# Reordering work inside the software-pipelined pass of a fused linear-attention and expert-attention kernel: output finish, residual add, norm inverse, key/value staging, and two dropped queue waits

A Trainium2 kernel in raw Bass, reviewed for correctness before it was run.

## The reference

~~~python
import numpy as np
import jax
import jax.numpy as jnp
def _softmax(x, axis=-1):
    return jax.nn.softmax(x, axis=axis)
def _gelu(x):
    return jax.nn.gelu(x, approximate=True)
def _silu(x):
    return jax.nn.silu(x)
def _sigmoid(x):
    return jax.nn.sigmoid(x)
def _layernorm(x, axis=-1, eps=1e-05):
    m = jnp.mean(x, axis=axis, keepdims=True)
    v = jnp.var(x, axis=axis, keepdims=True)
    return (x - m) / jnp.sqrt(v + eps)
def _scatter_add(tgt, idx, src, axis=0):
    return tgt.at[idx].add(src)
def _segment_sum(src, seg, n):
    return jax.ops.segment_sum(src, seg, n)
kernel_name = 'mk_prb_d1_jaxref_r8_46eddd'
def setup_inputs(seed: int=0):
    np.random.seed(seed)
    _w = jnp.asarray
    def _L0_attn_setup():
        import jax, jax.numpy as jnp
        import numpy as np
        NUM_HEADS = 16
        EMBED_DIM = 128
        def _linear_attention(x, Wq, bq, Wk, bk, Wv, bv, Wo, bo):
            B, S, D = x.shape
            H = NUM_HEADS
            hd = D // H
            v = (x @ Wv + bv).reshape(B, S, H, hd)
            q = (x @ Wq + bq).reshape(B, S, H, hd)
            k = (x @ Wk + bk).reshape(B, S, H, hd)
            q = jax.nn.elu(q) + 1.0
            k = jax.nn.elu(k) + 1.0
            qT = q.transpose(1, 0, 2, 3)
            kT = k.transpose(1, 0, 2, 3)
            vT = v.transpose(1, 0, 2, 3)
            s0 = jnp.zeros((B, H, hd, hd), dtype=x.dtype)
            z0 = jnp.zeros((B, H, hd), dtype=x.dtype)
            def step(carry, qkv):
                s, z = carry
                q_i, k_i, v_i = qkv
                s = s + jnp.einsum('bhd,bhm->bhdm', k_i, v_i)
                z = z + k_i
                qs = jnp.einsum('bhd,bhdm->bhm', q_i, s)
                qz = jnp.einsum('bhd,bhd->bh', q_i, z)[..., None]
                return ((s, z), qs / (qz + 1e-06))
            (_, _), values = jax.lax.scan(step, (s0, z0), (qT, kT, vT))
            values = values.transpose(1, 0, 2, 3).reshape(B, S, D)
            return values @ Wo + bo
        key = jax.random.key(seed)
        ks = jax.random.split(key, 6)
        B, S, D = (4, 256, EMBED_DIM)
        sc = 1.0 / np.sqrt(D)
        return {'x': jax.random.normal(ks[0], (B, S, D), dtype=jnp.float32), 'mask': jnp.ones((B, S), dtype=jnp.int32), 'Wq': jax.random.normal(ks[1], (D, D), dtype=jnp.float32) * sc, 'bq': jnp.zeros((D,), dtype=jnp.float32), 'Wk': jax.random.normal(ks[2], (D, D), dtype=jnp.float32) * sc, 'bk': jnp.zeros((D,), dtype=jnp.float32), 'Wv': jax.random.normal(ks[3], (D, D), dtype=jnp.float32) * sc, 'bv': jnp.zeros((D,), dtype=jnp.float32), 'Wo': jax.random.normal(ks[4], (D, D), dtype=jnp.float32) * sc, 'bo': jnp.zeros((D,), dtype=jnp.float32)}
    _L0_attn_in = _L0_attn_setup()
    def _L0_ffn_setup():
        import jax, jax.numpy as jnp
        import numpy as np
        HIDDEN = 128
        HEAD_DIM = 64
        N_EXPERTS = 16
        MIN_EXPERTS = 2
        B, T = (4, 256)
        def _normalize(x, axis):
            n = jnp.sqrt(jnp.sum(x * x, axis=axis, keepdims=True))
            return x / jnp.maximum(n, 1e-12)
        def _ste(x):
            hard = jax.lax.stop_gradient((x > 0).astype(x.dtype))
            return hard + x - jax.lax.stop_gradient(x)
        def _gating(hidden_states, sim_matrix, gates):
            b, t, c = hidden_states.shape
            flat = hidden_states.reshape(b * t, c)
            logits = _normalize(flat, -1) @ _normalize(sim_matrix, 0) - jax.nn.sigmoid(gates)
            gated = jax.nn.relu(logits)
            mask = _ste(gated)
            inactive = jnp.sum(mask, axis=1) == 0
            _, fb_idx = jax.lax.top_k(logits, MIN_EXPERTS)
            fb = jnp.zeros_like(mask).at[jnp.arange(b * t)[:, None], fb_idx].set(1.0)
            fb_applied = inactive[:, None] & (fb > 0)
            mask = jnp.where(fb_applied, 1.0, mask)
            masked_logits = jnp.where(mask > 0, gated, -jnp.inf)
            return jax.nn.softmax(masked_logits, axis=-1).reshape(b, t, -1)
        key = jax.random.key(seed)
        ks = jax.random.split(key, 6)
        xav_qkv = float(np.sqrt(6.0 / (HIDDEN + HEAD_DIM)))
        return {'hidden_states': jax.random.normal(ks[0], (B, T, HIDDEN), dtype=jnp.float32), 'sim_matrix': jax.random.normal(ks[1], (HIDDEN, N_EXPERTS), dtype=jnp.float32), 'gates': jnp.zeros((N_EXPERTS,), dtype=jnp.float32), 'q_proj': jax.random.uniform(ks[2], (N_EXPERTS, HIDDEN, HEAD_DIM), jnp.float32, -xav_qkv, xav_qkv), 'k_proj': jax.random.uniform(ks[3], (N_EXPERTS, HIDDEN, HEAD_DIM), jnp.float32, -xav_qkv, xav_qkv), 'v_proj': jax.random.uniform(ks[4], (N_EXPERTS, HIDDEN, HEAD_DIM), jnp.float32, -xav_qkv, xav_qkv), 'o_proj': jax.random.uniform(ks[5], (N_EXPERTS, HEAD_DIM, HIDDEN), jnp.float32, -xav_qkv, xav_qkv)}
    _L0_ffn_in = _L0_ffn_setup()
    _d = {'L0_attn_x': _L0_attn_in['x'], 'L0_attn_mask': _L0_attn_in['mask'], 'L0_attn_Wq': _L0_attn_in['Wq'], 'L0_attn_bq': _L0_attn_in['bq'], 'L0_attn_Wk': _L0_attn_in['Wk'], 'L0_attn_bk': _L0_attn_in['bk'], 'L0_attn_Wv': _L0_attn_in['Wv'], 'L0_attn_bv': _L0_attn_in['bv'], 'L0_attn_Wo': _L0_attn_in['Wo'], 'L0_attn_bo': _L0_attn_in['bo'], 'L0_ffn_sim_matrix': _L0_ffn_in['sim_matrix'], 'L0_ffn_gates': _L0_ffn_in['gates'], 'L0_ffn_q_proj': _L0_ffn_in['q_proj'], 'L0_ffn_k_proj': _L0_ffn_in['k_proj'], 'L0_ffn_v_proj': _L0_ffn_in['v_proj'], 'L0_ffn_o_proj': _L0_ffn_in['o_proj']}
    _x0 = _d['L0_attn_x']
    _d['L0_attn_x'] = jax.random.normal(jax.random.fold_in(jax.random.key(seed), 1), (8, 512, 128), dtype=_x0.dtype)
    del _x0
    return _d
def reference(L0_attn_x, L0_attn_mask, L0_attn_Wq, L0_attn_bq, L0_attn_Wk, L0_attn_bk, L0_attn_Wv, L0_attn_bv, L0_attn_Wo, L0_attn_bo, L0_ffn_sim_matrix, L0_ffn_gates, L0_ffn_q_proj, L0_ffn_k_proj, L0_ffn_v_proj, L0_ffn_o_proj):
    def _L0_attn_ref(x, mask, Wq, bq, Wk, bk, Wv, bv, Wo, bo):
        import jax, jax.numpy as jnp
        import numpy as np
        NUM_HEADS = 16
        EMBED_DIM = 128
        def _linear_attention(x, Wq, bq, Wk, bk, Wv, bv, Wo, bo):
            B, S, D = x.shape
            H = NUM_HEADS
            hd = D // H
            v = (x @ Wv + bv).reshape(B, S, H, hd)
            q = (x @ Wq + bq).reshape(B, S, H, hd)
            k = (x @ Wk + bk).reshape(B, S, H, hd)
            q = jax.nn.elu(q) + 1.0
            k = jax.nn.elu(k) + 1.0
            qT = q.transpose(1, 0, 2, 3)
            kT = k.transpose(1, 0, 2, 3)
            vT = v.transpose(1, 0, 2, 3)
            s0 = jnp.zeros((B, H, hd, hd), dtype=x.dtype)
            z0 = jnp.zeros((B, H, hd), dtype=x.dtype)
            def step(carry, qkv):
                s, z = carry
                q_i, k_i, v_i = qkv
                s = s + jnp.einsum('bhd,bhm->bhdm', k_i, v_i)
                z = z + k_i
                qs = jnp.einsum('bhd,bhdm->bhm', q_i, s)
                qz = jnp.einsum('bhd,bhd->bh', q_i, z)[..., None]
                return ((s, z), qs / (qz + 1e-06))
            (_, _), values = jax.lax.scan(step, (s0, z0), (qT, kT, vT))
            values = values.transpose(1, 0, 2, 3).reshape(B, S, D)
            return values @ Wo + bo
        return _linear_attention(x, Wq, bq, Wk, bk, Wv, bv, Wo, bo)
    def _L0_ffn_ref(hidden_states, sim_matrix, gates, q_proj, k_proj, v_proj, o_proj):
        import jax, jax.numpy as jnp
        import numpy as np
        HIDDEN = 128
        HEAD_DIM = 64
        N_EXPERTS = 16
        MIN_EXPERTS = 2
        B, T = (4, 256)
        def _normalize(x, axis):
            n = jnp.sqrt(jnp.sum(x * x, axis=axis, keepdims=True))
            return x / jnp.maximum(n, 1e-12)
        def _ste(x):
            hard = jax.lax.stop_gradient((x > 0).astype(x.dtype))
            return hard + x - jax.lax.stop_gradient(x)
        def _gating(hidden_states, sim_matrix, gates):
            b, t, c = hidden_states.shape
            flat = hidden_states.reshape(b * t, c)
            logits = _normalize(flat, -1) @ _normalize(sim_matrix, 0) - jax.nn.sigmoid(gates)
            gated = jax.nn.relu(logits)
            mask = _ste(gated)
            inactive = jnp.sum(mask, axis=1) == 0
            _, fb_idx = jax.lax.top_k(logits, MIN_EXPERTS)
            fb = jnp.zeros_like(mask).at[jnp.arange(b * t)[:, None], fb_idx].set(1.0)
            fb_applied = inactive[:, None] & (fb > 0)
            mask = jnp.where(fb_applied, 1.0, mask)
            masked_logits = jnp.where(mask > 0, gated, -jnp.inf)
            return jax.nn.softmax(masked_logits, axis=-1).reshape(b, t, -1)
        b, t, c = hidden_states.shape
        rw = _gating(hidden_states, sim_matrix, gates)
        q = jnp.einsum('bte,bted->btd', rw, jnp.einsum('btc,ecd->bted', hidden_states, q_proj))
        k = jnp.einsum('bte,bted->btd', rw, jnp.einsum('btc,ecd->bted', hidden_states, k_proj))
        v = jnp.einsum('bte,bted->btd', rw, jnp.einsum('btc,ecd->bted', hidden_states, v_proj))
        scale = 1.0 / jnp.sqrt(jnp.asarray(HEAD_DIM, dtype=q.dtype))
        scores = jnp.einsum('bqd,bkd->bqk', q, k) * scale
        causal = jnp.tril(jnp.ones((t, t), dtype=bool))
        scores = jnp.where(causal, scores, -jnp.inf)
        attn = jnp.einsum('bqk,bkd->bqd', jax.nn.softmax(scores, axis=-1), v)
        mixed = attn[:, :, None, :] * rw[..., None]
        return jnp.einsum('bted,edc->btc', mixed, o_proj)
    x = L0_attn_x
    xn = _layernorm(x, axis=-1)
    x = x + _L0_attn_ref(xn, L0_attn_mask, L0_attn_Wq, L0_attn_bq, L0_attn_Wk, L0_attn_bk, L0_attn_Wv, L0_attn_bv, L0_attn_Wo, L0_attn_bo) + _L0_ffn_ref(xn, L0_ffn_sim_matrix, L0_ffn_gates, L0_ffn_q_proj, L0_ffn_k_proj, L0_ffn_v_proj, L0_ffn_o_proj)
    return x
_drawn_inputs = setup_inputs
def setup_inputs(seed=0):
    import zlib
    import numpy as np
    out = dict(_drawn_inputs(seed))
    spreads = {'L0_attn_bq': (0.0, 0.8),
     'L0_attn_bk': (0.0, 0.8),
     'L0_attn_bv': (0.0, 0.1),
     'L0_attn_bo': (0.0, 0.1),
     'L0_ffn_gates': (0.0, 0.1)}
    factors = {'L0_attn_Wq': 2.892}
    for name, (base, spread) in spreads.items():
        noise = np.random.default_rng([zlib.crc32(name.encode()), seed]).standard_normal(out[name].shape)
        drawn = base * np.exp(spread * noise) if base else spread * noise
        out[name] = jnp.asarray(drawn.astype(out[name].dtype))
    for name, factor in factors.items():
        out[name] = (out[name] * factor).astype(out[name].dtype)
    return out
~~~

## The kernel before

This version passed the check below.

Parts that the change does not touch are left out, as marked.

~~~python
from contextlib import ExitStack
import concourse.bass as bass
from concourse import mybir
F32 = mybir.dt.float32
F16 = mybir.dt.float16
BF16 = mybir.dt.bfloat16
ALU = mybir.AluOpType
ACT = mybir.ActivationFunctionType
AX = mybir.AxisListType
P = 128
BIG = 1.0e30
LN_EPS = 1e-5
NORM_EPS = 1e-12
DEN_EPS = 1e-6
def due(count):
    return not isinstance(count, int) or count > 0
class Chain:
    def __init__(self, engine, semaphore, per_pass, index):
        self.engine, self.semaphore, self.n = engine, semaphore, 0
        self.per_pass, self.index = per_pass, index
    def step(self, instruction):
        self.n += 1
# ... lines 23 to 26 left out
def build(nc, x_in, wq_in, bq_in, wk_in, bk_in, wv_in, bv_in, wo_in, bo_in,
          sim_in, gates_in, eq_in, ek_in, ev_in, eo_in, out):
    B, T, D = x_in.shape
    E, _, HD = eq_in.shape
    NT = T // P
    C = 32
    CT = P // C
    NC = T // C
    H, M = 16, 8
    G = 4
    S4 = H // G
    M1 = M + 1
    VW = H * M1
    W3 = 3 * HD
    PAIRS = E // 2
    STACKS = 16 * 3 * CT
    W3_PARTS = 4
    YN = NT * PAIRS
    TMP = 4
    DB = 3
    ND = NC // DB
    SCALE = float(HD) ** -0.5
    assert D == P and H * M == D and NC == 16 and ND * DB == NC - 1
    ctx = ExitStack()
    with ctx:
        def sb(name, shape, dt=F32):
            return ctx.enter_context(nc.sbuf_tensor(name, shape, dt))
        def sem(name):
            return ctx.enter_context(nc.semaphore(name))
# ... lines 56 to 142 left out
        y_ps = [ctx.enter_context(nc.psum_tensor(f"y_ps{n}", [P, 2, 256], F32)) for n in range(2)]
        out_ps = ctx.enter_context(nc.psum_tensor("out_ps", [P, NT, D], F32))
        g_ps = [ctx.enter_context(nc.psum_tensor(f"g_ps{n}", [P, 512], F32)) for n in range(5)]
# ... lines 146 to 202 left out
        k_tok_ready = sem("k_tok_ready")
        kv_high_ready = sem("kv_high_ready")
        kv_low_ready = sem("kv_low_ready")
        kv_stacked = sem("kv_stacked")
        score_ready = sem("score_ready")
        score_masked = sem("score_masked")
        d_ready = sem("d_ready")
        d_masked = sem("d_masked")
        state_ready = sem("state_ready")
# ... lines 212 to 253 left out
        def _(sp):
            sp.dma_start(x[:, :, :], x_of(0)).then_inc(x_loaded, 16)
            sp.dma_start(sim[:, :], sim_in).then_inc(gate_loaded, 16)
            sp.dma_start(gates[:, :], gates_in.partition_broadcast(P)).then_inc(gate_loaded, 16)
            for n, w in enumerate((eq_in, ek_in, ev_in)):
                sp.dma_start(stage[:, :, n * HD:(n + 1) * HD],
                             w.rearrange("e c d -> c e d")).then_inc(experts_loaded, 16)
            sp.dma_start(eo[:, :, :], eo_in.rearrange("(p u) d c -> (u d) p c", u=2))\
              .then_inc(out_w_loaded, 16)
            sp.dma_start(wo[:, :], wo_in).then_inc(out_w_loaded, 16)
            sp.dma_start(bo_row[:, :], bo_in.partition_broadcast(P)).then_inc(out_w_loaded, 16)
            def spread_values(first, last):
                for s in range(first, last):
                    for j in range(CT):
                        sp.dma_start(v_blocks[C * s:C * s + C, j:NC:CT, s, :, :],
                                     v_ones[C * j:C * j + C, :, s, :, :]).then_inc(v_spread, 16)
            def body(b, attn, norm):
                if norm:
                    sp.wait_ge(xn_ready, (b + 1) * NT)
                    sp.dma_start(x[:, :, :], x_of(b + 1)).then_inc(x_loaded, 16)
                if attn:
                    if due(b - 1):
                        sp.wait_ge(res_ready, b - 1)
                    sp.dma_start(x_res[:, :, :], x_of(b - 1)).then_inc(xr_loaded, 16)
                if due(b * NT):
                    sp.wait_ge(la_ready, b * NT)
                if isinstance(b, int) and b == 0:
                    sp.wait_ge(blocks_zero, 1)
                sp.wait_ge(v_ready, b + 1)
                spread_values(0, 1)
                if due(b * ND):
                    sp.wait_ge(d_ready, b * ND)
                sp.wait_ge(kv_high_ready, 2 * (b + 1))
                sp.wait_ge(kv_low_ready, 2 * (b + 1))
                for r, pair in enumerate((slice(1, 3), slice(0, 3, 2), slice(1, 4, 2))):
                    for j in range(CT):
                        sp.dma_start(kv_stack[C * r:C * r + C, j, :, :, :],
                                     kv_parts[C * j:C * j + C, :, pair, :]).then_inc(kv_stacked, 16)
                spread_values(1, S4)
                if attn:
                    if due(b):
                        sp.wait_ge(out_ready, b)
                    sp.dma_start(out_of(b - 1), out_sb[:, :, :]).then_inc(out_stored, 16)
            passes(body)(sp)
            sp.wait_ge(res_ready, B - 1)
            sp.dma_start(x_res[:, :, :], x_of(B - 1)).then_inc(xr_loaded, 16)
            sp.wait_ge(out_ready, B)
            sp.dma_start(out_of(B - 1), out_sb[:, :, :]).then_inc(out_stored, 16)
            sp.wait_ge(out_stored, 16 * B)
        @block.gpsimd
        def _(pool):
            g = nc.gpsimd
            g.memset(ident[:, :], 0.0).then_inc(filled, 1)
            g.memset(ones[:, :], 1.0)
            g.memset(half[:, :], 0.5)
            g.memset(half16[:, :], 0.5)
            g.memset(neg_half[:, :], -0.5).then_inc(filled, 1)
            pool.wait_ge(filled, 2)
            g.affine_select(out=ident[:, :], in_=ident[:, :], compare_op=ALU.not_equal,
                            fill=1.0, base=0, pattern=[[-1, P]], channel_multiplier=1)\
             .then_inc(ident_ready, 1)
# ... lines 315 to 319 left out
            def norm_powers_2(n):
                pool.wait_ge(norm_sq_ready, n + 1)
                g.tensor_tensor(nrm[:, 2, :], nrm[:, 1, :], half[:, :], ALU.pow).then_inc(norm_ready, 1)
            def residual(a):
                pool.wait_ge(xr_loaded, (a + 1) * 16)
                if due(a):
# ... lines 326 to 330 left out
            ADDS = 3
            def y_add(b, first, last):
                for n in range(first, last):
                    i, p = n // PAIRS, n % PAIRS
                    if p % 2 == 0 or p == 1:
                        continue
                    count = i * ADDS + (p - 3) // 2
# ... lines 338 to 342 left out
            def y_finish(b, i):
# ... lines 344 to 356 left out
                g.tensor_tensor(qkv[:, i, :, :, :], odd, even, ALU.add).then_inc(qkv_ready, 1)
            def place_k(b):
                pool.wait_ge(k_ready, b + 1)
                if due(b * NT):
                    pool.wait_ge(score_ready, b * NT)
                for s in range(2, S4):
                    g.tensor_tensor(k_places[:, :, s, :], k_t[:, :].rearrange("p (c t) -> p c t", t=C),
                                    place_mask[:, s:s + 1].unsqueeze(2).broadcast_to([P, NC, C]), ALU.mult)\
                     .then_inc(k_places_ready, 1)
            def state_add(b, first, last):
                for c in range(first, last):
                    pool.wait_ge(d_masked, b * ND + c // DB + 1)
                    if c == 0:
                        if due(b * NT):
# ... lines 371 to 393 left out
                    rows = slice(C * s, C * s + C)
                    consts.step(g.affine_select(out=place_mask[rows, :], in_=place_mask[rows, :],
                                                compare_op=ALU.is_ge, fill=0.0, base=base,
                                                pattern=[[-side * M, S4]], channel_multiplier=side))
            g.memset(pair_sel[:, :, :, :], 0.0).then_inc(places_ready, 1)
            g.memset(v_blocks[:, :, :, :, :], 0.0).then_inc(blocks_zero, 1)
            consts.step(g.tensor_copy(ident_bf[:, :], ident[:, :]))
            consts.step(g.affine_select(out=future_bf[:, :], in_=future_bf[:, :], compare_op=ALU.is_ge,
                                        fill=-BIG, base=0, pattern=[[-1, P]], channel_multiplier=1))
            for s in range(S4):
                rows = slice(C * s, C * s + C)
                consts.step(g.affine_select(out=past[rows, :], in_=past[rows, :], compare_op=ALU.is_ge,
                                            fill=0.0, base=0, pattern=[[1, C]], channel_multiplier=-1))
            view = block_mask[:, :].rearrange("p (s g m) -> p s g m", s=S4, g=G)
            for side, base in ((1, 0), (-1, M - 1)):
                consts.step(g.affine_select(out=view, in_=view, compare_op=ALU.is_ge, fill=0.0, base=base,
                                            pattern=[[-side * M, S4], [-side * M * S4, G], [0, M1]],
                                            channel_multiplier=side))
            pool.wait_ge(places_ready, 1)
            for part in range(3):
                consts.step(g.affine_select(out=pair_sel[:, :, :, :], in_=pair_sel[:, :, :, :],
                                            compare_op=ALU.not_equal, fill=1.0, base=-E * part,
                                            pattern=[[-2, PAIRS], [-1, 2], [0, HD]],
                                            channel_multiplier=1))
            consts.end()
            g.memset(y_sum[:, 0, 0, 0:1], 0.0).then_inc(const_ready, 1)
            def body(b, attn, norm):
                place_k(b)
                y_add(b, 0, 8)
                if attn:
                    residual(b - 1)
                y_add(b, 8, 14)
                if norm:
                    norm_powers_1(b + 1)
                y_add(b, 14, 16)
                state_add(b, 0, 3)
                y_add(b, 16, 18)
                state_add(b, 3, 6)
                state_add(b, 6, 8)
                if norm:
                    norm_powers_2(b + 1)
                state_add(b, 8, 10)
                y_add(b, 18, 20)
                state_add(b, 10, 12)
                y_add(b, 20, 22)
                state_add(b, 12, 15)
                y_add(b, 22, 24)
                y_finish(b, 0)
                y_add(b, 24, 28)
                y_finish(b, 1)
                y_add(b, 28, 30)
                y_finish(b, 2)
                y_add(b, 30, 32)
                y_finish(b, 3)
            passes(body)(pool)
            residual(B - 1)
        @block.scalar
        def _(act):
            a_ = nc.scalar
            act.dma_start(lin_w[:, 0, :], wq_in).then_inc(lin_loaded, 16)
            act.dma_start(lin_w[:, 1, :], wk_in).then_inc(lin_loaded, 16)
            act.dma_start(wv_raw[:, :], wv_in).then_inc(lin_loaded, 16)
            act.dma_start(bqk[:, 0:1], bq_in.rearrange("(p a) -> p a", a=1)).then_inc(lin_loaded, 16)
            act.dma_start(bqk[:, 1:2], bk_in.rearrange("(p a) -> p a", a=1)).then_inc(lin_loaded, 16)
            act.dma_start(bv_raw[:, :], bv_in.partition_broadcast(P)).then_inc(lin_loaded, 16)
            act.wait_ge(gate_loaded, 16 * 2)
            a_.activation(sig[:, 0, :], gates[:, :], ACT.Exp, scale=-1.0).then_inc(gates_exp, 1)
            def xt_high(n):
                act.wait_ge(xt_ready, n + 1)
                if due(n):
                    act.wait_ge(xt_moved, n)
                if due(n):
                    act.wait_ge(logits_ready, n)
                a_.activation(next_hi, g_ps[4][:, :], ACT.Copy).then_inc(xt_hi_ready, 1)
            def gate_exp(n):
                act.wait_ge(gate_arg_ready, n + 1)
# ... lines 470 to 497 left out
            def group_q(b, first, last):
# ... lines 499 to 501 left out
                for g in range(first, last):
                    rows = slice(C * g, C * g + C)
                    a_.activation(q_groups[rows, :, g, :],
                                  q_t[rows, :].rearrange("p (c t) -> p c t", t=C), ACT.Copy)\
                      .then_inc(q_groups_ready, 1)
            def kv_high(b):
                act.wait_ge(v_ready, b + 1)
                if due(b * STACKS):
                    act.wait_ge(kv_stacked, b * STACKS)
                a_.activation(kv_parts[:, :, 2, :], v_ones[:, :, :, :, :].rearrange("p i s g m -> p i (s g m)"),
                              ACT.Copy).then_inc(kv_high_ready, 1)
                act.wait_ge(k_tok_ready, b + 1)
                a_.activation(kv_parts[:, :, 1, 0:D], g_ps[2][:, :].rearrange("p (i f) -> p i f", f=D), ACT.Copy)\
                 .then_inc(kv_high_ready, 1)
            def soft_exp(a, i):
                act.wait_ge(neg_max_ready, a * NT + i + 1)
# ... lines 518 to 540 left out
                    act.wait_ge(mixed_ready, a * PAIRS)
                a_.activation(attn_t[:, :], g_ps[0][:, :], ACT.Copy).then_inc(attn_t_ready, 1)
                act.wait_ge(rwo_tr_ready, a + 1)
                if due(a):
                    act.wait_ge(rwb_ready, a * PAIRS)
                a_.activation(rwo_t[:, :], g_ps[1].bitcast(BF16)[:, 0:T], ACT.Copy)\
                  .then_inc(rwo_t_ready, 1)
            def val_out(b):
                act.wait_ge(val_tr_ready, b + 1)
                if due(b):
                    act.wait_ge(wo_added, b)
                a_.activation(val_t[:, :], g_ps[2][:, :], ACT.Copy).then_inc(val_t_ready, 1)
            xt_high(0)
            act.wait_ge(experts_loaded, 16 * 3)
            for n in range(W3_PARTS):
                part = slice(n * E // W3_PARTS, (n + 1) * E // W3_PARTS)
                a_.activation(w3_hi[:, part, :], stage[:, part, :], ACT.Copy).then_inc(w3_hi_ready, 1)
            gate_exp(0)
            act.wait_ge(lin_loaded, 16 * 6)
            act.wait_ge(zeros_ready, 1)
            def body(b, attn, norm):
                elu_pieces(b)
                y_scale(b, 0, 2)
                if attn:
                    qk_high(b - 1)
                y_scale(b, 2, 4)
                group_q(b, 0, 2)
                y_scale(b, 4, 6)
                group_q(b, 2, 4)
                kv_high(b)
                if attn:
                    soft_exp(b - 1, 0)
                    soft_exp(b - 1, 1)
                y_scale(b, 6, 8)
                if attn:
                    soft_exp(b - 1, 2)
                y_scale(b, 8, 10)
                if attn:
                    soft_exp(b - 1, 3)
                y_scale(b, 10, 12)
                if attn:
                    probs_out(b - 1, 0)
                y_scale(b, 12, 14)
                if attn:
                    probs_out(b - 1, 1)
                    probs_out(b - 1, 2)
                y_scale(b, 14, 16)
                if attn:
                    probs_out(b - 1, 3)
                y_scale(b, 16, 18)
                if attn:
                    attn_out(b - 1)
                y_scale(b, 18, 20)
                if norm:
                    xt_high(b + 1)
                y_scale(b, 20, 26)
                if norm:
                    gate_exp(b + 1)
                y_scale(b, 26, 30)
                val_out(b)
                y_scale(b, 30, 32)
# ... lines 602 to 608 left out
            attn_out(a)
        @block.vector
        def _(dve):
            v = nc.vector
            def row_stats(n, first, last):
                dve.wait_ge(x_loaded, (n + 1) * 16)
                for i in range(first, last):
                    v.bn_stats(stats[:, i, :], x[:, i, :]).then_inc(row_stats_ready, 1)
            def variance(n):
                st = Chain(dve, stats_step, STATS, n)
                dve.wait_ge(row_stats_ready, (n + 1) * NT)
                v.memset(wait_pad[:, :], 0.0)
                for i in range(NT):
                    last = v.bn_aggr(mv[:, i, :], stats[:, i, :])
                st.step(last)
                v.tensor_scalar(var_eps[:, :], mv[:, :, 1], LN_EPS, None, ALU.add).then_inc(var_ready, 1)
                return st
            def normalise(n, st):
                dve.wait_ge(rstd_ready, n + 1)
                st.step(v.tensor_tensor(nrm[:, 0, :], mv[:, :, 1], rstd[:, :], ALU.mult))
                st.step(v.tensor_tensor(nrm[:, 4, :], nrm[:, 0, :], rstd[:, :], ALU.mult))
                v.tensor_scalar(nrm[:, 1, :], nrm[:, 4, :], float(D), None, ALU.mult)\
                 .then_inc(norm_sq_ready, 1)
                if due(n):
                    dve.wait_ge(xt_ready, n)
                for i in range(NT):
                    v.tensor_scalar(xn[:, i, :], x[:, i, :], mv[:, i, 0:1], rstd[:, i:i + 1],
                                    ALU.subtract, ALU.mult).then_inc(xn_ready, 1)
                dve.wait_ge(norm_ready, n + 1)
                st.step(v.tensor_scalar(nrm[:, 0, :], nrm[:, 2, :], NORM_EPS, None, ALU.max))
                st.step(v.reciprocal(nrm[:, 3, :], nrm[:, 0, :]))
                st.end()
            STATS = 5
            def xt_low(n):
                dve.wait_ge(xt_hi_ready, n + 1)
                v.tensor_tensor(next_lo, g_ps[4][:, :], next_hi, ALU.subtract).then_inc(xt_lo_ready, 1)
            def xt_move(n):
                dve.wait_ge(xt_lo_ready, n + 1)
                if due(n * YN // 2):
                    dve.wait_ge(y_ready[0], n * YN // 2)
                if due(n * YN // 2):
                    dve.wait_ge(y_ready[1], n * YN // 2)
                v.tensor_copy(xt_now[:, :, :], xt_next[:, :, :]).then_inc(xt_moved, 1)
            GATES = 19
            def over_e(t):
                return t.unsqueeze(2).broadcast_to([P, NT, E])
            def over_i(t):
                return t.unsqueeze(1).broadcast_to([P, NT, E])
            top, top_relu, top_rank, second, second_rank, idle, total, inv = \
                (gmax[:, k, :] for k in range(8))
            logits = logit[:, 1, :, :]
            below, ranked, first, rest, below2, ranked2, both, fallback, active, weight = \
                (gate_sb[:, k, :, :] for k in range(10))
            def gate_logits(n):
                st = Chain(dve, gate_step, GATES, n)
                dve.wait_ge(logits_ready, n + 1)
                v.tensor_tensor(logit[:, 0, :, :], g_ps[2][:, 0:NT * E].rearrange("p (i e) -> p i e", e=E),
# ... lines 666 to 701 left out
            def gate_weights(n):
# ... lines 703 to 706 left out
                v.tensor_tensor(rw[:, :, :], weight, over_e(inv), ALU.mult).then_inc(rw_ready, 1)
            def y_add(b, first, last):
                for n in range(first, last):
                    i, p = n // PAIRS, n % PAIRS
# ... lines 711 to 739 left out
            def elu(b, first, last):
                for n in range(first, last):
# ... lines 742 to 753 left out
                    v.scalar_tensor_tensor(out=dst[:, :], in0=elu_e[:, n, :], scalar=1.0, in1=elu_r[:, n, :],
                                           op0=ALU.min, op1=ALU.add).then_inc(ready, 1)
            def place_k(b):
                dve.wait_ge(k_ready, b + 1)
                if due(b * NT):
# ... lines 759 to 762 left out
            def mask_scores(b, i):
# ... lines 764 to 766 left out
                v.tensor_tensor(scores[:, i, :].rearrange("p (a q) -> p a q", q=C),
                                g_ps[3 + i % 2][:, :].rearrange("p (a q) -> p a q", q=C),
                                past[:, :].unsqueeze(1).broadcast_to([P, CT * G, C]), ALU.mult)\
                 .then_inc(score_masked, 1)
            def kv_low(b):
                dve.wait_ge(kv_high_ready, 2 * b + 1)
                v.tensor_tensor(kv_parts[:, :, 3, :], v_ones[:, :, :, :, :].rearrange("p i s g m -> p i (s g m)"),
                                kv_parts[:, :, 2, :], ALU.subtract).then_inc(kv_low_ready, 1)
                dve.wait_ge(kv_high_ready, 2 * b + 2)
                v.tensor_tensor(kv_parts[:, :, 0, 0:D], g_ps[2][:, :].rearrange("p (i f) -> p i f", f=D),
                                kv_parts[:, :, 1, 0:D], ALU.subtract).then_inc(kv_low_ready, 1)
            def mask_states(b, n):
                dve.wait_ge(d_ready, b * ND + n + 1)
                if due(b * (NC - 1)):
                    dve.wait_ge(state_ready, b * (NC - 1))
# ... lines 782 to 823 left out
                st.step(v.tensor_tensor(rwo[:, 1, :, :], rwo[:, 0, :, :], rwo_parts[:, :, 0:E], ALU.subtract))
                st.step(v.tensor_copy(rwo_parts[:, :, E:2 * E], rwo[:, 1, :, :]))
                v.tensor_tensor(rwo_parts[:, :, 2 * E:3 * E], rwo[:, 1, :, :], rwo_parts[:, :, E:2 * E],
                                ALU.subtract).then_inc(rwo_ready, 1)
                st.end()
            def mix(a, p):
                dve.wait_ge(rwb_ready, a * PAIRS + p + 1)
                dve.wait_ge(attn_t_ready, a + 1)
                if due(a * PAIRS + max(p - 1, 0)):
                    dve.wait_ge(pair_added, a * PAIRS + max(p - 1, 0))
                v.tensor_tensor(mixed[:, p % 2, :], g_ps[p % 2][:, :], attn_t[:, :], ALU.mult)\
                 .then_inc(mixed_ready, 1)
            def finish(a):
                dve.wait_ge(pair_added, (a + 1) * PAIRS)
                dve.wait_ge(res_ready, a + 1)
                if due(a * 16):
                    dve.wait_ge(out_stored, a * 16)
                v.tensor_tensor(out_sb[:, :, :], out_ps[:, :, :], res[:, :, :], ALU.add)\
                 .then_inc(out_ready, 1)
            v.memset(kv_stack[3 * C:P, :, :, :, :], 0.0)
            v.memset(kv_parts[:, :, 0:2, D:VW], 0.0)
            v.memset(rwo_parts[:, :, :], 0.0)
            row_stats(0, 0, NT)
            st = variance(0)
            dve.wait_ge(gate_loaded, 16 * 2)
            consts = Chain(dve, dve_const_step, 10, 0)
            consts.step(v.tensor_tensor(sim_sq[:, :], sim[:, :], sim[:, :], ALU.mult))
            normalise(0, st)
            dve.wait_ge(sim_norm, 1)
            v.tensor_copy(sim_r[:, 0, :], g_ps[0][:, 0:E]).then_inc(sim_norm_read, 1)
            dve.wait_ge(gates_exp, 1)
            consts.step(v.tensor_scalar(sig[:, 1, :], sig[:, 0, :], 1.0, None, ALU.add))
            consts.step(v.reciprocal(sigmoid[:, :], sig[:, 1, :]))
            v.memset(q_groups[:, :, :, :], 0.0).then_inc(zeros_ready, 1)
            dve.wait_ge(sim_root, 1)
            consts.step(v.tensor_scalar(sim_r[:, 2, :], sim_r[:, 1, :], NORM_EPS, None, ALU.max))
            consts.step(v.reciprocal(sim_r[:, 3, :], sim_r[:, 2, :]))
            consts.step(v.tensor_tensor(sim_r[:, 0, :], sim[:, :], sim_r[:, 3, :], ALU.mult))
            consts.step(v.tensor_copy(sim_hi[:, :], sim_r[:, 0, :]))
            v.tensor_tensor(sim_lo[:, :], sim_r[:, 0, :], sim_hi[:, :], ALU.subtract).then_inc(sim_ready, 1)
            xt_low(0)
            xt_move(0)
            gate = gate_logits(0)
            dve.wait_ge(lin_loaded, 16 * 6)
            by_place = "p (g s m) -> p s g m"
            v.tensor_copy(bv_row[:, :].rearrange("p (s g m) -> p s g m", g=G, m=M),
                          bv_raw[:, :].rearrange(by_place, g=G, m=M))
            consts.step(v.tensor_copy(lin_w[:, 2, :].rearrange("p (s g m) -> p s g m", g=G, m=M),
                                      wv_raw[:, :].rearrange(by_place, g=G, m=M)))
            consts.step(v.tensor_copy(lin_hi[:, :, :], lin_w[:, :, :]))
            v.tensor_tensor(lin_lo[:, :, :], lin_w[:, :, :], lin_hi[:, :, :], ALU.subtract)\
             .then_inc(lin_ready, 1)
            dve.wait_ge(rank_ready, 1)
            gate_first(gate)
            def w3_low(n):
                part = slice(n * E // W3_PARTS, (n + 1) * E // W3_PARTS)
                dve.wait_ge(w3_hi_ready, n + 1)
                v.tensor_tensor(w3_lo[:, part, :], stage[:, part, :], w3_hi[:, part, :], ALU.subtract)\
                 .then_inc(w3_ready, 1)
            w3_low(0)
            gate_second(gate)
            gate_active(0, gate)
            gate_weights(0)
            dve.wait_ge(places_ready, 1)
            consts.step(v.memset(wait_pad[:, :], 0.0))
            consts.end()
            def body(b, attn, norm):
                elu(b, 0, 1)
                y_add(b, 0, 2)
                if isinstance(b, int) and b == 0:
                    w3_low(1)
                elu(b, 1, 2)
                if isinstance(b, int) and b == 0:
                    for n in range(2, W3_PARTS):
                        w3_low(n)
                if attn and (not isinstance(b, int) or b > 1):
                    finish(b - 2)
                y_add(b, 2, 4)
                if attn:
                    qk_low(b - 1)
                values(b)
                y_add(b, 4, 6)
                place_k(b)
                kv_low(b)
                if attn:
                    row_max(b - 1, 0)
                    row_max(b - 1, 1)
                y_add(b, 6, 8)
                if attn:
                    row_max(b - 1, 2)
                if isinstance(b, int) and b == 0:
                    dve.wait_ge(const_ready, 1)
                mask_scores(b, 0)
                y_add(b, 8, 10)
                mask_scores(b, 1)
                if norm:
                    row_stats(b + 1, 0, 2)
                if attn:
                    row_max(b - 1, 3)
                y_add(b, 10, 12)
                mask_scores(b, 2)
                if norm:
                    row_stats(b + 1, 2, NT)
                y_add(b, 12, 14)
                mask_scores(b, 3)
                if norm:
                    st = variance(b + 1)
                y_add(b, 14, 16)
                mask_states(b, 0)
                mask_states(b, 1)
                if attn:
                    output_weights(b - 1)
                y_add(b, 16, 18)
                mask_states(b, 2)
                mask_states(b, 3)
                if norm:
                    normalise(b + 1, st)
                mask_states(b, 4)
                y_add(b, 18, 20)
                if norm:
                    xt_low(b + 1)
                if attn:
                    mix(b - 1, 0)
                    mix(b - 1, 1)
                y_add(b, 20, 22)
                if attn:
                    mix(b - 1, 2)
                if norm:
                    gate = gate_logits(b + 1)
                la_values(b, 0)
                y_add(b, 22, 24)
                if norm:
                    gate_first(gate)
                if attn:
                    mix(b - 1, 3)
                y_add(b, 24, 26)
                if norm:
                    gate_second(gate)
                if attn:
                    mix(b - 1, 4)
                la_values(b, 1)
                y_add(b, 26, 28)
                if attn:
                    mix(b - 1, 5)
                y_add(b, 28, 30)
                if attn:
                    mix(b - 1, 6)
                    mix(b - 1, 7)
                if norm:
                    xt_move(b + 1)
                y_add(b, 30, 32)
                keep_weights(b)
                if norm:
                    gate_active(b + 1, gate)
                if norm:
                    gate_weights(b + 1)
            passes(body)(dve)
            a = B - 1
            finish(a - 1)
            qk_low(a)
            for i in range(NT):
                row_max(a, i)
            output_weights(a)
            for p in range(PAIRS):
                mix(a, p)
            finish(a)
        @block.tensor
        def _(pe):
            t_ = nc.tensor
            def product(dst, lhs, rhs, done=None, start=True):
# ... lines 994 to 996 left out
                last = t_.matmul(dst, ll, rh, start=False, stop=True)
                if done is not None:
                    last.then_inc(done, 1)
            pe.wait_ge(ident_ready, 1)
# ... lines 1001 to 1011 left out
            def gate_logits(n):
                pe.wait_ge(xt_lo_ready, n + 1)
                if due(n * ND):
                    pe.wait_ge(d_masked, n * ND)
                for i in range(NT):
                    product(g_ps[2][:, i * E:(i + 1) * E], (tile(next_hi, i), tile(next_lo, i)),
                            (sim_hi[:, :], sim_lo[:, :]), logits_ready if i == NT - 1 else None)
            def y_pairs(b, first, last):
                for n in range(first, last):
# ... lines 1021 to 1027 left out
                    cols = slice(2 * p, 2 * p + 2)
                    if isinstance(b, int) and b == 0 and i == 0:
                        pe.wait_ge(w3_ready, p * W3_PARTS // PAIRS + 1)
                    product(y_view[n % 2], (tile(xt_hi, i), tile(xt_lo, i)),
# ... lines 1032 to 1068 left out
            def chunk_states(b, n):
# ... lines 1070 to 1074 left out
                else:
                    if due(b * ND + n - 1):
                        pe.wait_ge(d_masked, b * ND + n - 1)
                for m in range(DB):
                    c = n * DB + m
                    i, j = c // CT, c % CT
                    last = t_.matmul(g_ps[2 + n % 2][:, m * VW:(m + 1) * VW], kv_stack[:, j, i, 0, 0:D],
                                     kv_stack[:, j, i, 1, :], start=True, stop=True)
                last.then_inc(d_ready, 1)
            def la_tile(b, i, norm):
                pe.wait_ge(v_spread, 16 * 16 * (b + 1))
# ... lines 1086 to 1090 left out
                if i == 2:
                    pe.wait_ge(d_masked, b * ND + 4)
                bank = g_ps[(4, 3)[i // 2]]
                o = bank[:, (i % 2) * VW:(i % 2 + 1) * VW]
# ... lines 1095 to 1107 left out
            def val_transpose(b, norm):
                pe.wait_ge(val_ready, (b + 1) * 2)
                pe.wait_ge(d_masked, (b + 1) * ND)
                if norm:
                    pe.wait_ge(logits_read, b + 2)
# ... lines 1113 to 1175 left out
            def add_pair(a, p):
                pe.wait_ge(mixed_ready, a * PAIRS + p + 1)
                for i in range(NT):
                    last = t_.matmul(out_ps[:, i, :], mixed[:, p % 2, i * P:(i + 1) * P], eo[:, p, :],
                                     start=False, stop=(p == PAIRS - 1 and i == NT - 1),
                                     skip_group_check=True)
                last.then_inc(pair_added, 1)
            def output_pair(a, p):
                add_pair(a, p)
                if p + 2 < PAIRS:
                    spread_weights(a, p + 2)
            xn_transpose(0)
            pe.wait_ge(sim_ready, 1)
            gate_logits(0)
            pe.wait_ge(lin_ready, 1)
            def body(b, attn, norm):
                projections(b)
                if isinstance(b, int) and b == 1:
                    pe.wait_ge(const_ready, 1)
                y_pairs(b, 0, 2)
                if attn:
                    qk_transpose(b - 1)
                y_pairs(b, 2, 4)
                k_to_tokens(b)
                y_pairs(b, 4, 6)
                if attn:
                    soft_scores(b - 1, 0)
                    soft_scores(b - 1, 1)
                    start_output(b - 1)
                y_pairs(b, 6, 8)
                if attn:
                    soft_scores(b - 1, 2)
                score(b, 0)
                score(b, 1)
                y_pairs(b, 8, 10)
                if attn:
                    soft_scores(b - 1, 3)
                y_pairs(b, 10, 12)
                score(b, 2)
                if attn:
                    probs_transpose(b - 1, 0)
                y_pairs(b, 12, 14)
                score(b, 3)
                if attn:
                    probs_transpose(b - 1, 1)
                    probs_transpose(b - 1, 2)
                y_pairs(b, 14, 16)
                if attn:
                    probs_transpose(b - 1, 3)
                chunk_states(b, 0)
                chunk_states(b, 1)
                y_pairs(b, 16, 18)
                chunk_states(b, 2)
                chunk_states(b, 3)
                if attn:
                    attend(b - 1)
                chunk_states(b, 4)
                y_pairs(b, 18, 20)
                if norm:
                    xn_transpose(b + 1)
                if attn:
                    spread_weights(b - 1, 0)
                    spread_weights(b - 1, 1)
                y_pairs(b, 20, 22)
                la_tile(b, 0, norm)
                if attn:
                    output_pair(b - 1, 0)
                if norm:
                    gate_logits(b + 1)
                la_tile(b, 1, norm)
                y_pairs(b, 22, 24)
                la_tile(b, 2, norm)
                if attn:
# ... lines 1249 to 1281 left out
_INS = ["L0_attn_x", "L0_attn_Wq", "L0_attn_bq", "L0_attn_Wk", "L0_attn_bk", "L0_attn_Wv", "L0_attn_bv",
        "L0_attn_Wo", "L0_attn_bo", "L0_ffn_sim_matrix", "L0_ffn_gates", "L0_ffn_q_proj", "L0_ffn_k_proj",
        "L0_ffn_v_proj", "L0_ffn_o_proj"]
def kernel(**inputs):
# ... lines 1286 to 1291 left out
    for name in _INS:
        a = _np.ascontiguousarray(inputs[name])
        arrays[name] = a
        args.append(nc.dram_tensor(name, a.shape, _mybir.dt.from_np(a.dtype), kind="ExternalInput").ap())
    shape = inputs["L0_attn_x"].shape
    args.append(nc.dram_tensor("out", shape, _mybir.dt.float32, kind="ExternalOutput").ap())
# ... lines 1298 to 1301 left out
~~~

## The change

The edit rebalances the five engine streams within each pass so that work on the critical path issues earlier. `kv_high` and `kv_low` move ahead of other work so that the key/value stack DMAs start sooner, and the norm inverse is split from `normalise` so the vector engine does not stall on the pool engine. The `finish`, `residual` and `start_output` of earlier batches move later, where there is slack. Two waits on the sync queue are dropped because `kv_low_ready` already implies them.

~~~diff
--- before.py
+++ after.py
@@ -280,11 +280,8 @@
                 if isinstance(b, int) and b == 0:
                     sp.wait_ge(blocks_zero, 1)
                 sp.wait_ge(v_ready, b + 1)
                 spread_values(0, 1)
-                if due(b * ND):
-                    sp.wait_ge(d_ready, b * ND)
-                sp.wait_ge(kv_high_ready, 2 * (b + 1))
                 sp.wait_ge(kv_low_ready, 2 * (b + 1))
                 for r, pair in enumerate((slice(1, 3), slice(0, 3, 2), slice(1, 4, 2))):
                     for j in range(CT):
                         sp.dma_start(kv_stack[C * r:C * r + C, j, :, :, :],
@@ -418,27 +415,25 @@
             consts.end()
             g.memset(y_sum[:, 0, 0, 0:1], 0.0).then_inc(const_ready, 1)
             def body(b, attn, norm):
                 place_k(b)
-                y_add(b, 0, 8)
-                if attn:
-                    residual(b - 1)
-                y_add(b, 8, 14)
+                y_add(b, 0, 14)
                 if norm:
                     norm_powers_1(b + 1)
                 y_add(b, 14, 16)
                 state_add(b, 0, 3)
+                state_add(b, 3, 5)
+                if norm:
+                    norm_powers_2(b + 1)
                 y_add(b, 16, 18)
-                state_add(b, 3, 6)
-                state_add(b, 6, 8)
-                if norm:
-                    norm_powers_2(b + 1)
-                state_add(b, 8, 10)
+                state_add(b, 5, 10)
                 y_add(b, 18, 20)
                 state_add(b, 10, 12)
                 y_add(b, 20, 22)
                 state_add(b, 12, 15)
                 y_add(b, 22, 24)
+                if attn:
+                    residual(b - 1)
                 y_finish(b, 0)
                 y_add(b, 24, 28)
                 y_finish(b, 1)
                 y_add(b, 28, 30)
@@ -565,12 +560,13 @@
                     qk_high(b - 1)
                 y_scale(b, 2, 4)
                 group_q(b, 0, 2)
                 y_scale(b, 4, 6)
+                kv_high(b)
                 group_q(b, 2, 4)
-                kv_high(b)
                 if attn:
                     soft_exp(b - 1, 0)
+                if attn:
                     soft_exp(b - 1, 1)
                 y_scale(b, 6, 8)
                 if attn:
                     soft_exp(b - 1, 2)
@@ -633,8 +629,9 @@
                     dve.wait_ge(xt_ready, n)
                 for i in range(NT):
                     v.tensor_scalar(xn[:, i, :], x[:, i, :], mv[:, i, 0:1], rstd[:, i:i + 1],
                                     ALU.subtract, ALU.mult).then_inc(xn_ready, 1)
+            def norm_inverse(n, st):
                 dve.wait_ge(norm_ready, n + 1)
                 st.step(v.tensor_scalar(nrm[:, 0, :], nrm[:, 2, :], NORM_EPS, None, ALU.max))
                 st.step(v.reciprocal(nrm[:, 3, :], nrm[:, 0, :]))
                 st.end()
@@ -848,8 +845,9 @@
             dve.wait_ge(gate_loaded, 16 * 2)
             consts = Chain(dve, dve_const_step, 10, 0)
             consts.step(v.tensor_tensor(sim_sq[:, :], sim[:, :], sim[:, :], ALU.mult))
             normalise(0, st)
+            norm_inverse(0, st)
             dve.wait_ge(sim_norm, 1)
             v.tensor_copy(sim_r[:, 0, :], g_ps[0][:, 0:E]).then_inc(sim_norm_read, 1)
             dve.wait_ge(gates_exp, 1)
             consts.step(v.tensor_scalar(sig[:, 1, :], sig[:, 0, :], 1.0, None, ALU.add))
@@ -895,20 +893,18 @@
                 elu(b, 1, 2)
                 if isinstance(b, int) and b == 0:
                     for n in range(2, W3_PARTS):
                         w3_low(n)
-                if attn and (not isinstance(b, int) or b > 1):
-                    finish(b - 2)
                 y_add(b, 2, 4)
                 if attn:
                     qk_low(b - 1)
                 values(b)
                 y_add(b, 4, 6)
-                place_k(b)
-                kv_low(b)
                 if attn:
                     row_max(b - 1, 0)
                     row_max(b - 1, 1)
+                kv_low(b)
+                place_k(b)
                 y_add(b, 6, 8)
                 if attn:
                     row_max(b - 1, 2)
                 if isinstance(b, int) and b == 0:
@@ -920,8 +916,10 @@
                     row_stats(b + 1, 0, 2)
                 if attn:
                     row_max(b - 1, 3)
                 y_add(b, 10, 12)
+                if attn and (not isinstance(b, int) or b > 1):
+                    finish(b - 2)
                 mask_scores(b, 2)
                 if norm:
                     row_stats(b + 1, 2, NT)
                 y_add(b, 12, 14)
@@ -948,8 +946,9 @@
                 y_add(b, 20, 22)
                 if attn:
                     mix(b - 1, 2)
                 if norm:
+                    norm_inverse(b + 1, st)
                     gate = gate_logits(b + 1)
                 la_values(b, 0)
                 y_add(b, 22, 24)
                 if norm:
@@ -1200,9 +1199,8 @@
                 y_pairs(b, 4, 6)
                 if attn:
                     soft_scores(b - 1, 0)
                     soft_scores(b - 1, 1)
-                    start_output(b - 1)
                 y_pairs(b, 6, 8)
                 if attn:
                     soft_scores(b - 1, 2)
                 score(b, 0)
@@ -1216,8 +1214,9 @@
                     probs_transpose(b - 1, 0)
                 y_pairs(b, 12, 14)
                 score(b, 3)
                 if attn:
+                    start_output(b - 1)
                     probs_transpose(b - 1, 1)
                     probs_transpose(b - 1, 2)
                 y_pairs(b, 14, 16)
                 if attn:
~~~

## The check

The check is the build for the chip, then a run in the instruction-level simulator with its race detector on. The run must end, and the outputs must be finite and agree with the reference within bounds. The ways it can end:

A. it passes
B. a data race: two accesses to the same memory (SBUF, PSUM or DRAM) that nothing orders, a PSUM bank conflict among them
C. a semaphore race: a wait that different increments can meet, or an increment or clear that is not ordered with a wait and can change what the wait sees
D. deadlock or hang: instructions wait on each other for ever, whether the build finds the cycle, the simulator stops, or the run times out
E. NaN or inf turns up in an output or on the way
F. wrong values: finite, but they differ from the reference by more than the check allows
G. a read of memory that was never written or still holds another tile's data, or an access out of bounds
H. the build refuses the kernel: no space, an operand or instruction that the hardware rules do not allow, or a check of the builder such as low-precision accumulation
I. the chip stops the program with an error

## The review, before the run

**Dropped SP waits.** The `kv_stack` DMAs now wait only on `kv_low_ready, 2 * (b + 1)`.
- The second half of `kv_low(b)` waits `kv_high_ready, 2 * b + 2`, so both ACT writes to `kv_parts` are covered transitively.
- For reuse of `kv_stack`, `mask_states(b - 1, 4)` waited `d_ready` >= (b-1)*5+5 = b*ND on DVE before `kv_low(b)`. PE's earlier reads are therefore ordered. Safe.
- `kv_high` still waits `kv_stacked` at b*192, which is 12 DMAs times 16. Safe.

**`norm_inverse` split.** The chain makes 1 step in `variance`, 2 in `normalise` and 2 in `norm_inverse`, which equals `STATS = 5`. It is called at startup and before each `gate_logits(b + 1)`. Safe.

**`norm_powers_2` earlier on Pool.** Pool now blocks on `norm_sq_ready` before `y_add(b, 16, 18)`. For n = 16 and 17, p is 0 and 1, which Pool skips, so it withholds nothing there. `state_add(b, 3, 5)` needs only `mask_states(b, 1)`, which precedes `normalise`. No cycle found.

**`kv_high`/`group_q` and `kv_low`/`place_k` swaps.** `kv_high` needs `v_ready` and `k_to_tokens`, and neither depends on `group_q(b, 2, 4)`. `score` comes later on PE. No cycle found.

**`residual` and `start_output` later.** Both still precede their consumers: `finish` of that batch runs in the next pass, and the output pairs come after `start_output`. Their waits are partly hidden, but the order looks consistent.

**`finish(b - 2)` later on DVE.** This is the place that deserves the least trust, because `finish` also releases the SP queue.

SP ends `body(b)` with `sp.wait_ge(out_ready, b)` and then stores `out_of(b - 1)`. The b-th increment of `out_ready` comes from `finish(b - 1)`, which DVE runs in pass b+1. SP therefore stays parked at the end of each attention pass until DVE is partway into the next one.

Only after that does SP begin its next body, whose first act is `sp.dma_start(x[:, :, :], x_of(b + 1)).then_inc(x_loaded, 16)`.

Before the change, `finish` came after `elu(b, 1, 2)`. Nothing ahead of it needed SP's current pass. Now it follows `y_add(b, 10, 12)`, and `row_stats(b + 1, 0, 2)` lies ahead of it in the same stream. `row_stats(n)` begins with `dve.wait_ge(x_loaded, (n + 1) * 16)`.

Numbers for pass 2:
- SP pass 0 has no attention part, so it reaches pass 1 and loads x_of(2). `x_loaded` reaches 48.
- SP ends pass 1 at `wait_ge(out_ready, 1)`, which needs `finish(0)`.
- DVE pass 1 skips `finish` (`b > 1` fails). Its `row_stats(2, ...)` needs 48, which is met.
- DVE pass 2 reaches `row_stats(3, 0, 2)` and waits for `x_loaded` >= 64. The missing 16 come from x_of(3), issued at the top of SP pass 2.
- SP cannot enter pass 2 until `finish(0)`, which now sits behind that `row_stats` in DVE order.

DVE waits for SP and SP waits for DVE. Both streams are in order, and no other instruction increments `x_loaded` or `out_ready`. B = 8, so `norm` holds in pass 2 and the cycle is reached. It does not matter whether the middle passes are unrolled or looped. PE, ACT and Pool then stall behind DVE.

**Layout and numerics.** No shape, dtype or arithmetic changes, so nothing suggests wrong values or NaN ahead of the stall. A race in passes 0 and 1 from the hidden PSUM bank waits is possible but unsupported by the visible code.

Chances: A 4%, B 3%, C 1%, D 90%, E 0.5%, F 0.5%, G 0.5%, H 0.3%, I 0.2%.

Forecast: D

## The result

The version deadlocked.

~~~text
DeadlockException: Deadlock detected!
simulate(): machine quiescent with 19 timeline(s) still parked — deadlock:
  core 0 I-129: parked on SemWait { wait: SyncWait { sync_type: semaphore, id: 190, ant_name: Some("out_ready"), wait_mode: sem_ge_imm, wait_value: Some(1), wait_reg: None }, receive_overhead_ns: 0 }
  core 0 I-1324: parked on SemWait { wait: SyncWait { sync_type: semaphore, id: 175, ant_name: Some("neg_max_ready"), wait_mode: sem_ge_reg, wait_value: None, wait_reg: Some("Activation_tmp_1320") }, receive_overhead_ns: 4 }
  core 0 I-2420: parked on SemWait { wait: SyncWait { sync_type: semaphore, id: 121, ant_name: Some("x_loaded"), wait_mode: sem_ge_reg, wait_value: None, wait_reg: Some("DVE_tmp_2417") }, receive_overhead_ns: 7 }
  core 0 I-2421: parked on DeviceAcquire { device: Engine { engine: DVE, component: WAIT_STAGE }, role: OTHER, parts: DeviceParts { mask: 65535, mode: 0 } }
  core 0 I-2423: parked on DeviceAcquire { device: Engine { engine: DVE, component: WAIT_STAGE }, role: OTHER, parts: DeviceParts { mask: 65535, mode: 0 } }
  core 0 I-4129: parked on DeviceAcquire { device: Engine { engine: PE, component: WAIT_STAGE }, role: OTHER, parts: DeviceParts { mask: 65535, mode: 0 } }
  core 0 I-4129: parked on SemWait { wait: SyncWait { sync_type: semaphore, id: 142, ant_name: Some("y_added_v"), wait_mode: sem_ge_reg, wait_value: None, wait_reg: Some("PE_tmp_4126") }, receive_overhead_ns: 29 }
  core 0 I-4130: parked on DeviceAcquire { device: Engine { engine: PE, component: WAIT_STAGE }, role: OTHER, parts: DeviceParts { mask: 65535, mode: 0 } }
  core 0 I-4131: parked on DeviceAcquire { device: Engine { engine: PE, component: WAIT_STAGE }, role: OTHER, parts: DeviceParts { mask: 65535, mode: 0 } }
  core 0 I-4133: parked on DeviceAcquire { device: Engine { engine: PE, component: WAIT_STAGE }, role: OTHER, parts: DeviceParts { mask: 65535, mode: 0 } }
  core 0 I-4134: parked on DeviceAcquire { device: Engine { engine: PE, component: WAIT_STAGE }, role: OTHER, parts: DeviceParts { mask: 65535, mode: 0 } }
  core 0 I-4135: parked on DeviceAcquire { device: Engine { engine: PE, component: WAIT_STAGE }, role: OTHER, parts: DeviceParts { mask: 65535, mode: 0 } }
  core 0 I-4138: parked on DeviceAcquire { device: Engine { engine: PE, component: WAIT_STAGE }, role: OTHER, parts: DeviceParts { mask: 65535, mode: 0 } }
  core 0 I-603: parked on SemWait { wait: SyncWait { sync_type: semaphore, id: 143, ant_name: Some("y_scaled_s"), wait_mode: sem_ge_reg, wait_value: None, wait_reg: Some("Pool_tmp_599") }, receive_overhead_ns: 8 }
[cut]
~~~

## The repair

A later version passed the same check. Against the failing version:

~~~diff
--- before.py
+++ after.py
@@ -281,25 +281,26 @@
                     sp.wait_ge(blocks_zero, 1)
                 sp.wait_ge(v_ready, b + 1)
                 spread_values(0, 1)
                 sp.wait_ge(kv_low_ready, 2 * (b + 1))
                 for r, pair in enumerate((slice(1, 3), slice(0, 3, 2), slice(1, 4, 2))):
                     for j in range(CT):
                         sp.dma_start(kv_stack[C * r:C * r + C, j, :, :, :],
                                      kv_parts[C * j:C * j + C, :, pair, :]).then_inc(kv_stacked, 16)
                 spread_values(1, S4)
-                if attn:
-                    if due(b):
-                        sp.wait_ge(out_ready, b)
-                    sp.dma_start(out_of(b - 1), out_sb[:, :, :]).then_inc(out_stored, 16)
+                if attn and (not isinstance(b, int) or b > 1):
+                    sp.wait_ge(out_ready, b - 1)
+                    sp.dma_start(out_of(b - 2), out_sb[:, :, :]).then_inc(out_stored, 16)
             passes(body)(sp)
             sp.wait_ge(res_ready, B - 1)
             sp.dma_start(x_res[:, :, :], x_of(B - 1)).then_inc(xr_loaded, 16)
+            sp.wait_ge(out_ready, B - 1)
+            sp.dma_start(out_of(B - 2), out_sb[:, :, :]).then_inc(out_stored, 16)
             sp.wait_ge(out_ready, B)
             sp.dma_start(out_of(B - 1), out_sb[:, :, :]).then_inc(out_stored, 16)
             sp.wait_ge(out_stored, 16 * B)
         @block.gpsimd
         def _(pool):
             g = nc.gpsimd
             g.memset(ident[:, :], 0.0).then_inc(filled, 1)
             g.memset(ones[:, :], 1.0)
             g.memset(half[:, :], 0.5)
~~~

## Which parts matter

Each of these was run through the same check:

- only the part of the repair at lines 290 to 293 (from `if attn:`) of the failing version: deadlocked, as before
- only the part of the repair at lines 297 to 297 (from `sp.wait_ge(out_ready, B)`) of the failing version: deadlocked, as before

## Why

**The lines.** The holder is on DVE. The failing version moved `finish(b - 2)` from just after `elu(b, 1, 2)` to just after `y_add(b, 10, 12)`. That places it behind `row_stats(b + 1, 0, 2)` in the same stream. `row_stats(n)` starts with `dve.wait_ge(x_loaded, (n + 1) * 16)`.

The waiter is on SP. `body(b)` opens by loading `x_of(b + 1)`, which raises `x_loaded`. It closes with `sp.wait_ge(out_ready, b)` and the store of `out_of(b - 1)`. The b-th increment of `out_ready` comes from `finish(b - 1)`, which DVE runs in pass b + 1.

**The order of events.**
1. SP issues `x_of(0)` at start, `x_of(1)` in pass 0 and `x_of(2)` in pass 1. `x_loaded` stands at 48.
2. SP ends pass 1 on `out_ready` >= 1, which `finish(0)` must supply. This matches I-129, parked on `out_ready` with `wait_value: Some(1)`.
3. DVE is to run `finish(0)` in pass 2. Ahead of it stands `row_stats(3, 0, 2)`, which needs 64.
4. The missing 16 come from `x_of(3)`, at the top of SP pass 2. SP cannot get there.

I-2420 is parked on `x_loaded` with a register value that is not printed. With SP held at 48, the visible waits for 32 and 48 are already met. The first one that can park is 64, in pass 2.

The other streams follow. `row_max(b - 1, 3)` also comes after that `row_stats`, which fits ACT parked on `neg_max_ready`. PE on `y_added_v` and Pool on `y_scaled_s` then fit as stalls behind DVE and ACT.

Before the change, `finish` stood ahead of `row_stats`, so `out_ready` rose without needing SP's next pass.

**The repair.** In `body`, SP now waits `out_ready, b - 1` and stores `out_of(b - 2)`, only from pass 2 on. Pass 1 ends without that wait, so SP enters pass 2 and issues `x_of(3)`. `row_stats(3)` then passes, DVE reaches `finish(0)`, and SP's wait at the end of pass 2 is met within the same pass. The store now lags by the same two batches as `finish`.

The tail lines add the store this shift leaves over. The passes now store batches 0 to B - 3, six with B = 8. `finish(B - 1)` waits `out_stored, a * 16`, which is 112, or seven stores.

**The partial runs.** Both parts are needed.
- With the `body` part alone, only 96 is reached. By the code SP would wait at the tail for `out_ready` >= 8, while DVE waits for `out_stored` >= 112: a second cycle at the end. Its dump is not shown, so that place is counted from the code.
- With the tail part alone, the `body` wait is untouched, so the original cycle stands and the tail is never reached.

This is a cure. Each store still waits for its own `finish`, and each `finish` still waits for the earlier stores.

The dropped SP waits, the `kv_high` and `kv_low` swaps, `norm_inverse`, `residual` and `start_output` remain unchanged in the version that passed. None of them needed undoing. Moving `finish` back ahead of `row_stats` should also break the cycle; not run.

## On a chip

The chip would hang too: SP and DVE each wait in their own instruction stream on a semaphore that only the other's later instructions can raise. The Trainium skill's page "Debugging Trainium Hangs" lists an unsatisfiable set of semaphore waits as a cause of hangs, and such a run would end in the execution timeout. This rests on the code and that page; no chip run is shown.

## The review in hindsight

The review was right, and the dump fits its numbers, though it does not print the 64. The deciding step was to treat `finish` as the release of the SP queue as well as a DVE add. It then asked what stood ahead of `finish` at its new place: "`row_stats(b + 1, 0, 2)` lies ahead of it in the same stream". The counts of 48 against 64, and SP held on `out_ready` >= 1 at the end of pass 1, fit I-129 and I-2420.

One statement went further than the visible code: "no other instruction increments `x_loaded` or `out_ready`". Parts of the kernel were left out, so that was an inference; the deadlock bears it out.

The review also said that PE, ACT and Pool would stall behind DVE without naming a path. One could be inferred, though the body of `row_max` is left out: `row_max(b - 1, 3)` stands after the same `row_stats`, and the tool shows ACT parked on `neg_max_ready`.

## What to carry to other kernels

When an instruction that raises a semaphore moves later in an in-order stream, list every wait it has moved behind, and check whether the stream waiting for that semaphore must advance before one of those waits is met. Include DMA queues: a store wait at the end of one pass also holds back the load at the start of the next. When a store is shifted to a later pass, recount the drain, because here the shift without the extra tail store deadlocked as well.
